# A change to a kernel

A Trainium2 kernel in Tile for eight cores. Each change is traced through the code before it is run; then its result is given, and at the end why.

## The reference

~~~python
import numpy as np
import jax
import jax.numpy as jnp
def _softmax(x, axis=-1):
    return jax.nn.softmax(x, axis=axis)
def _gelu(x):
    return jax.nn.gelu(x, approximate=True)
def _silu(x):
    return jax.nn.silu(x)
def _sigmoid(x):
    return jax.nn.sigmoid(x)
def _layernorm(x, axis=-1, eps=1e-05):
    m = jnp.mean(x, axis=axis, keepdims=True)
    v = jnp.var(x, axis=axis, keepdims=True)
    return (x - m) / jnp.sqrt(v + eps)
def _scatter_add(tgt, idx, src, axis=0):
    return tgt.at[idx].add(src)
def _segment_sum(src, seg, n):
    return jax.ops.segment_sum(src, seg, n)
kernel_name = 'mk_adj_resnorm_d2_adj_r2_9cea06'
def setup_float32(seed: int=0):
    np.random.seed(seed)
    _w = jnp.asarray
    def _rec_inputs():
        import jax
        import jax.numpy as jnp
        _gk = jax.random.key(0)
        x = -9.806e-05 + 1 * jax.random.normal(jax.random.fold_in(_gk, 1), (4096, 128), jnp.float32)
        _w = (1.0 + jnp.arange(4096, dtype=jnp.float32)) ** (-0.5)
        _w = _w / _w.mean()
        _pij = jnp.clip(0.000976562 * _w[:, None] * _w[None, :], 0.0, 1.0)
        _a = jax.random.uniform(jax.random.fold_in(_gk, 2), (4096, 4096)) < _pij
        _a = jnp.logical_or(_a, jnp.eye(4096, dtype=bool))
        _af = _a.astype(jnp.float32)
        _af = _af * jax.random.uniform(jax.random.fold_in(_gk, 3), (4096, 4096), jnp.float32, 0.05, 1)
        adj = _af
        return (x, adj)
    x, adj = _rec_inputs()
    def _L0_gnn_setup():
        import jax, jax.numpy as jnp
        import numpy as np
        def _lap_mul(A, x):
            d = 1.0 / jnp.sqrt(jnp.sum(A, axis=-1))
            return d[:, None] * (A @ (d[:, None] * x))
        key = jax.random.key(0)
        k1, k2, k3, k4, k5, k6 = jax.random.split(key, 6)
        N, D_IN, D_OUT = (2048, 128, 128)
        x = jax.random.normal(k1, (N, D_IN), dtype=jnp.float32)
        A = jax.random.uniform(k2, (N, N), dtype=jnp.float32)
        s1 = 1.0 / np.sqrt(D_IN)
        W1 = jax.random.uniform(k3, (D_IN, D_OUT), minval=-s1, maxval=s1, dtype=jnp.float32)
        b1 = jax.random.uniform(k4, (D_OUT,), minval=-s1, maxval=s1, dtype=jnp.float32)
        W2 = jax.random.uniform(k5, (D_IN, D_OUT), minval=-s1, maxval=s1, dtype=jnp.float32)
        b2 = jax.random.uniform(k6, (D_OUT,), minval=-s1, maxval=s1, dtype=jnp.float32)
        return {'x': x, 'A': A, 'W1': W1, 'b1': b1, 'W2': W2, 'b2': b2, 'sigma': 1, 'k': 4}
    _L0_gnn_all = _L0_gnn_setup()
    _L0_gnn_in = {k: v for k, v in _L0_gnn_all.items() if k in ('W1', 'b1', 'W2', 'b2')}
    del _L0_gnn_all
    def _L1_gnn_setup():
        import jax, jax.numpy as jnp
        import numpy as np
        N = 4096
        D = 128
        key = jax.random.key(0)
        kx, ka, kw1, kw2 = jax.random.split(key, 4)
        x = jax.random.normal(kx, (N, D), dtype=jnp.float32)
        A = jax.random.uniform(ka, (N, N), dtype=jnp.float32)
        s = 0.05
        W1 = jax.random.normal(kw1, (D, D), dtype=jnp.float32) * s
        b1 = jnp.zeros((D,), dtype=jnp.float32)
        W2 = jax.random.normal(kw2, (D, D), dtype=jnp.float32) * s
        b2 = jnp.zeros((D,), dtype=jnp.float32)
        return {'x': x, 'A': A, 'W1': W1, 'b1': b1, 'W2': W2, 'b2': b2}
    _L1_gnn_all = _L1_gnn_setup()
    _L1_gnn_in = {k: v for k, v in _L1_gnn_all.items() if k in ('W1', 'b1', 'W2', 'b2')}
    del _L1_gnn_all
    return {'x': x, 'adj': adj, 'L0_gnn_W1': _L0_gnn_in['W1'], 'L0_gnn_b1': _L0_gnn_in['b1'], 'L0_gnn_W2': _L0_gnn_in['W2'], 'L0_gnn_b2': _L0_gnn_in['b2'], 'L1_gnn_W1': _L1_gnn_in['W1'], 'L1_gnn_b1': _L1_gnn_in['b1'], 'L1_gnn_W2': _L1_gnn_in['W2'], 'L1_gnn_b2': _L1_gnn_in['b2']}
def reference_float32(x, adj, L0_gnn_W1, L0_gnn_b1, L0_gnn_W2, L0_gnn_b2, L1_gnn_W1, L1_gnn_b1, L1_gnn_W2, L1_gnn_b2):
    import jax
    import jax.numpy as jnp
    def _L0_gnn_ref(x, A, W1, b1, W2, b2, sigma, k):
        import jax, jax.numpy as jnp
        import numpy as np
        def _lap_mul(A, x):
            d = 1.0 / jnp.sqrt(jnp.sum(A, axis=-1))
            return d[:, None] * (A @ (d[:, None] * x))
        z = _lap_mul(A, x) @ W1 + b1
        z = jax.nn.leaky_relu(z, negative_slope=0.1)
        sq = jnp.sum(z * z, axis=-1)
        d2 = sq[:, None] + sq[None, :] - 2.0 * (z @ z.T)
        d2 = jnp.maximum(d2, 0.0)
        S = jnp.sqrt(d2 + 1e-10)
        S = jnp.exp(-S / (2.0 * sigma))
        order = jnp.argsort(-S, axis=-1)
        ranks = jnp.argsort(order, axis=-1)
        S = jnp.where(ranks < k, S, 0.0)
        A2 = S + A
        out = _lap_mul(A2, x) @ W2 + b2
        return out
    def _L1_gnn_ref(x, A, W1, b1, W2, b2):
        import jax, jax.numpy as jnp
        import numpy as np
        N = 4096
        D = 128
        h = jax.nn.relu(jnp.matmul(A, jnp.matmul(x, W1)) + b1)
        h = jax.nn.relu(jnp.matmul(A, jnp.matmul(h, W2)) + b2)
        return h
    x = _layernorm(x + _L0_gnn_ref(x, adj, L0_gnn_W1, L0_gnn_b1, L0_gnn_W2, L0_gnn_b2, 1, 4), axis=-1)
    x = _layernorm(x + _L1_gnn_ref(x, adj, L1_gnn_W1, L1_gnn_b1, L1_gnn_W2, L1_gnn_b2), axis=-1)
    return x
_drawn_inputs = setup_float32
def setup_float32(seed=0):
    import zlib
    import numpy as np
    out = dict(_drawn_inputs(seed))
    spreads = {'L1_gnn_b1': (0.0, 0.1), 'L1_gnn_b2': (0.0, 0.1)}
    factors = {}
    for name, (base, spread) in spreads.items():
        noise = np.random.default_rng([zlib.crc32(name.encode()), seed]).standard_normal(out[name].shape)
        drawn = base * np.exp(spread * noise) if base else spread * noise
        out[name] = jnp.asarray(drawn.astype(out[name].dtype))
    for name, factor in factors.items():
        out[name] = (out[name] * factor).astype(out[name].dtype)
    return out
def setup_inputs():
    return {k: jnp.asarray(v).astype(jnp.bfloat16) for k, v in setup_float32(0).items()}
def reference(**inputs):
    out = reference_float32(**{k: v.astype(jnp.float32) for k, v in inputs.items()})
    return jax.tree.map(lambda v: v.astype(jnp.bfloat16), out)
~~~

## The kernel

This version passes the check below.

~~~python
from concourse import mybir, bass
F32 = mybir.dt.float32
BF = mybir.dt.bfloat16
F16 = mybir.dt.float16
I32 = mybir.dt.int32
U32 = mybir.dt.uint32
ACTF = mybir.ActivationFunctionType
ALU = mybir.AluOpType
AX = mybir.AxisListType
BETA = 2.0 ** -10
def input_shard_spec():
    s = (("core_a", "core_b", "hbm"), None)
    return {"x": s, "adj": s}
def kernel(tc, ins, outs):
    nc = tc.nc
    out = outs[0]
    te, ve, se, ge = nc.tensor, nc.vector, nc.scalar, nc.gpsimd
    with tc.sbuf_pool(name="sb", bufs=1) as sb, tc.psum_pool(name="ps", bufs=1) as pp, tc.tile_pool(
        name="dr", bufs=1, space=bass.MemoryType.DRAM
    ) as dr:
        A = sb.tile([128, 3, 4096], BF, name="A")
        AT = sb.tile([128, 8, 4, 512], BF, name="AT")
        xs = sb.tile([128, 4, 128], BF, name="xs")
        wts = {k: sb.tile([128, 128], BF, name=k) for k in ("L0_gnn_W1", "L0_gnn_W2", "L1_gnn_W1", "L1_gnn_W2")}
        Y1 = sb.tile([128, 4, 8, 128], F16, name="Y1")
        Z = sb.tile([128, 4, 8, 128], F16, name="Z")
        R = sb.tile([128, 8, 4, 128], BF, name="R")
        Y2 = sb.tile([128, 4, 8, 129], BF, name="Y2")
        X1 = sb.tile([128, 4, 8, 128], BF, name="X1")
        H2 = sb.tile([128, 4, 8, 128], BF, name="H2")
        FIN = sb.tile([128, 8, 4, 128], BF, name="FIN")
        T = dr.tile([4096, 128], BF, name="T")
        K = [sb.tile([128, 4120], F32, name="K%d" % i) for i in range(2)]
        with tc.collective(
            replica_groups=[list(range(8))],
            shared_outs=[Y1[:], Z[:], R[:], Y2[:], X1[:], H2[:], FIN[:], T[:]],
            sems=30,
        ) as cc, tc.manual_schedule():
            sems = list(cc.sems)
            def bcast(dst, src, pat, acq=None):
                s = sems.pop(0)
                inc = cc.remote_dma_broadcast_einops(dst, src, remote_sem=s, repeat=pat)
                cc.wait_inc(s, inc, acquire=[dst if acq is None else acq])
            def big(dt=F32, n=1024):
                return pp.tile([128, 1024 if dt == F32 else 2048], dt, name="big", tag="big", bufs=3)
            def misc(dt=F32, n=512):
                return big(dt)
            def acc(dt=F32):
                return pp.tile([128, 512 if dt == F32 else 1024], dt, name="acc", tag="acc", bufs=2)
            xv = ins["x"][:, :].rearrange("(p t) f -> p t f", p=128)
            av = ins["adj"][:, :].rearrange("(p t) j -> p t j", p=128)
            se.preload_act_table_set("natural_log_exp_and_others")
            se.dma_start(out=xs[:], in_=xv)
            brow = {k: sb.tile([1, 128], BF, name=k + "r") for k in ("L0_gnn_b1", "L0_gnn_b2", "L1_gnn_b2")}
            b1c0 = sb.tile([128, 1], BF, name="b1c0")
            for k in ("L0_gnn_W1", "L0_gnn_W2"):
                se.dma_start(out=wts[k][:], in_=ins[k][:, :])
            for k in brow:
                se.dma_start(out=brow[k][:], in_=ins[k][:].unsqueeze(0))
            pieces = [(t, h * 2048, 2048) for t in range(3) for h in range(2)] + [(3, q * 1024, 1024) for q in range(4)]
            def At(t, c0):
                if t == 3:
                    return A[:, 1, c0:c0 + 1024]
                return A[:, t, c0:c0 + 2048]
            def load(eng, *idx):
                for i in idx:
                    t, c0, n = pieces[i]
                    eng.dma_start(out=At(t, c0), in_=av[:, t, c0:c0 + n])
            load(nc.sync, 0, 1, 2, 3, 4)
            def load_rest():
                nc.sync.dma_start(out=b1c0[:], in_=ins["L1_gnn_b1"][:].unsqueeze(1))
                for k in ("L1_gnn_W1", "L1_gnn_W2"):
                    nc.sync.dma_start(out=wts[k][:], in_=ins[k][:, :])
            zero = sb.tile([128, 512], BF, name="zero")
            ve.memset(zero[:], 0.0)
            onesb = sb.tile([128, 128], BF, name="onesb")
            ve.memset(onesb[:], 1.0)
            def warm(n):
                junkp = misc()
                for _ in range(n):
                    te.matmul(junkp[:, 0:512], lhsT=zero[:, 0:128], rhs=zero[:], start=True, stop=True)
            warm(9)
            dif = sb.tile([128, 128], I32, name="dif")
            ge.iota(dif[:], pattern=[[1, 128]], base=0, channel_multiplier=-1)
            idb = sb.tile([128, 128], BF, name="idb")
            ve.tensor_scalar(idb[:], dif[:], 0.0, None, ALU.is_equal)
            idh = sb.tile([128, 128], F16, name="idh")
            ve.tensor_copy(out=idh[:], in_=idb[:])
            negb = sb.tile([128, 128], BF, name="negb")
            ve.memset(negb[:], -1.0)
            ve.memset(R[:], 0.0)
            eps5 = sb.tile([128, 1], F32, name="eps5")
            ve.memset(eps5[:], 1e-5)
            iop = sb.tile([128, 1], I32, name="iop")
            ge.iota(iop[:], pattern=[[0, 1]], base=0, channel_multiplier=1)
            iopf = sb.tile([128, 1], F32, name="iopf")
            ioh = sb.tile([128, 32], I32, name="ioh")
            ge.iota(ioh[:], pattern=[[1, 4], [512, 8]], base=0, channel_multiplier=0)
            iohf = sb.tile([128, 32], F16, name="iohf")
            for i in range(2):
                ge.iota(K[i][:, 0:4096].bitcast(U32), pattern=[[1, 4], [512, 8], [4, 128]], base=0,
                        channel_multiplier=0)
            xT = sb.tile([128, 512], BF, name="xT")
            xw1 = sb.tile([128, 4, 128], F32, name="xw1")
            xw2 = sb.tile([128, 4, 129], BF, name="xw2")
            xb = sb.tile([128, 4, 128], F32, name="xb")
            b1c = sb.tile([128, 1], F32, name="b1c")
            b2k = sb.tile([128, 128], BF, name="b2k")
            def xside1():
                m = misc(BF, 1024)
                for t in range(4):
                    te.transpose(m[:, t * 128:(t + 1) * 128], xs[:, t, :], idb[:])
                ve.tensor_copy(out=xT[:], in_=m[:, 0:512])
            def xside2():
                m = misc()
                for t in range(4):
                    te.matmul(m[:, t * 128:(t + 1) * 128], lhsT=xT[:, t * 128:(t + 1) * 128], rhs=wts["L0_gnn_W1"][:],
                              start=(t == 0), stop=(t == 3), skip_group_check=True)
                ve.tensor_copy(out=xw1[:].rearrange("p t f -> p (t f)"), in_=m[:, 0:512])
            def xside2b():
                m = big()
                for t in range(4):
                    te.matmul(m[:, t * 128:(t + 1) * 128], lhsT=xT[:, t * 128:(t + 1) * 128], rhs=wts["L0_gnn_W2"][:],
                              start=(t == 0), stop=(t == 3), skip_group_check=True)
                return m
            def xside2c(m):
                ve.tensor_copy(out=xw2[:, :, 0:128], in_=m[:, 0:512].rearrange("p (t f) -> p t f", t=4))
                ge.memset(xw2[:, :, 128], 1.0)
            mbs = sb.tile([128, 384], F32, name="mbs")
            def xside3():
                m = misc()
                for i, k in enumerate(("L0_gnn_b1", "L0_gnn_b2", "L1_gnn_b2")):
                    te.matmul(m[:, i * 128:(i + 1) * 128], lhsT=onesb[0:1, :], rhs=brow[k][:], start=(i == 0),
                              stop=(i == 2), skip_group_check=True)
                return m
            def xside4():
                for t in range(4):
                    ve.tensor_tensor(xb[:, t, :], mbs[:, 128:256], xs[:, t, :], ALU.add)
                ve.tensor_scalar(b2k[:], mbs[:, 256:384], 1.0 / 128, None, ALU.mult)
                ve.tensor_copy(out=iopf[:], in_=iop[:])
                ve.tensor_scalar(iohf[:], ioh[:], -1792.0, None, ALU.add)
                ve.tensor_copy(out=b1c[:], in_=b1c0[:])
            deg = sb.tile([128, 4], F32, name="deg")
            degp = sb.tile([128, 3, 2], F32, name="degp")
            ld = sb.tile([128, 4], F32, name="ld")
            d = sb.tile([128, 4], F32, name="d")
            y1 = sb.tile([128, 4, 128], F16, name="y1")
            def piece(t, c0, n, mid=None):
                ptt = big(BF, 2048)
                for q in range(n // 128):
                    a, tj = q // 4, q % 4
                    te.transpose(ptt[:, q * 128:(q + 1) * 128], At(t, c0)[:, a * 512 + tj:a * 512 + 512:4], idb[:])
                def evac(eng, a, m):
                    o = AT[:, c0 // 512 + a:c0 // 512 + a + m, :, t * 128:(t + 1) * 128]
                    i = ptt[:, a * 512:(a + m) * 512].rearrange("p (a b c) -> p a b c", a=m, b=4)
                    if eng is se:
                        se.activation(out=o, in_=i, func=ACTF.Copy)
                    else:
                        ve.tensor_copy(out=o, in_=i)
                for a in range(0, n // 512, 2):
                    evac(ve, a, 2)
                    if a == 0 and mid is not None:
                        mid()
            def accum(t, c0, n):
                junk = sb.tile([128, 2048], BF, name="junk", tag="junk", bufs=1)
                se.activation(out=junk[:], in_=At(t, c0), func=ACTF.Copy,
                              accum_out=degp[:, t, c0 // 2048:c0 // 2048 + 1])
            def degree(t):
                if t < 3:
                    se.activation(out=ld[:, t:t + 1], in_=degp[:, t, 0:1], func=ACTF.Ln, bias=degp[:, t, 1:2])
                else:
                    pd = misc()
                    for r in range(8):
                        for tj in range(4):
                            te.matmul(pd[:, 0:1], lhsT=AT[:, r, tj, t * 128:(t + 1) * 128], rhs=onesb[:, 0:1],
                                      start=(r == 0 and tj == 0), stop=(r == 7 and tj == 3))
                    se.activation(out=ld[:, t:t + 1], in_=pd[:, 0:1], func=ACTF.Ln)
                se.activation(out=d[:, t:t + 1], in_=ld[:, t:t + 1], func=ACTF.Exp, scale=-0.5)
                se.activation(out=y1[:, t, :], in_=xw1[:, t, :], func=ACTF.Copy, scale=d[:, t:t + 1])
                bcast(Y1[:, t, :, :], y1[:, t, :], "R p f -> S p R f")
                if t < 3:
                    ge.tensor_tensor(deg[:, t:t + 1], degp[:, t, 0:1], degp[:, t, 1:2], ALU.add)
                else:
                    ve.tensor_copy(out=deg[:, t:t + 1], in_=pd[:, 0:1])
            a1 = [acc(), acc()]
            def reg(a, t):
                return a[t % 2][:, (t // 2) * 128:(t // 2 + 1) * 128]
            def lap(a, Y, t, tj, start=False, stop=False, rs=range(8)):
                for r in rs:
                    te.matmul(a(t), lhsT=AT[:, r, tj, t * 128:(t + 1) * 128],
                              rhs=Y[:, tj, r, 0:128], start=start and r == 0, stop=stop and r == 7,
                              skip_group_check=True)
            def lap1(t, tj, rs=range(8)):
                lap(lambda t: reg(a1, t), Y1, t, tj, start=(tj == 0 and t < 2), stop=(tj == 3), rs=rs)
            xside1()
            accum(*pieces[0])
            accum(*pieces[1])
            piece(*pieces[0], mid=xside2)
            degree(0)
            load(se, 5)
            piece(*pieces[1])
            accum(*pieces[2])
            piece(*pieces[2])
            accum(*pieces[3])
            mb = xside3()
            piece(*pieces[3])
            ve.tensor_copy(out=mbs[:], in_=mb[:, 0:384])
            load(nc.sync, 6, 7, 8, 9)
            load_rest()
            degree(1)
            accum(*pieces[4])
            piece(*pieces[4])
            lap1(0, 0)
            lap1(1, 0)
            m2 = xside2b()
            xside2c(m2)
            accum(*pieces[5])
            piece(*pieces[5])
            degree(2)
            piece(*pieces[6])
            lap1(2, 0)
            piece(*pieces[7])
            lap1(0, 1)
            piece(*pieces[8])
            lap1(1, 1)
            piece(*pieces[9])
            lap1(2, 1)
            degree(3)
            lap1(3, 0)
            lap1(3, 1)
            bcast(T[:, :].rearrange("(r p t) f -> r p t f", r=8, t=4), xw2[:, :, 0:128], "R p t f -> S R p t f", T[:, :])
            xside4()
            for t in range(4):
                lap1(t, 2)
            zv = sb.tile([128, 4, 128], F32, name="zv")
            zn = sb.tile([128, 4, 128], F16, name="zn")
            zT = sb.tile([128, 4, 128], F16, name="zT")
            z2 = sb.tile([128, 4, 128], F16, name="z2")
            sq = sb.tile([128, 4], F32, name="sq")
            hm = sb.tile([128, 4, 3], BF, name="hm")
            r1 = sb.tile([128, 4], F32, name="r1")
            rT = sb.tile([3, 4, 128], BF, name="rT")
            cs = sb.tile([128, 4], F32, name="cs")
            al = sb.tile([128, 4], F32, name="al")
            nb = sb.tile([128, 4], F32, name="nb")
            ncs = sb.tile([128, 4], F32, name="ncs")
            def z_v(t):
                c = slice(t, t + 1)
                ve.scalar_tensor_tensor(zv[:, t, :], reg(a1, t), d[:, c], mbs[:, 0:128], ALU.mult, ALU.add)
            def z_n(t):
                ve.scalar_tensor_tensor(zn[:, t, :], zv[:, t, :], 0.1, zv[:, t, :], ALU.mult, ALU.max)
                junk = sb.tile([128, 128], F32, name="zsq", tag="zsq", bufs=2)
                se.activation(out=junk[:], in_=zn[:, t, :], func=ACTF.Square, accum_out=sq[:, t:t + 1])
            def z_t(t):
                zp[t] = acc(F16) if t == 3 else misc(F16)
                te.transpose(zp[t][:, 0:128], zn[:, t, :], idh[:])
            def sq_split(a, b, i, eng=ve):
                c = slice(a, b)
                if i == 0:
                    eng.tensor_copy(out=hm[:, c, 0], in_=sq[:, c])
                elif i == 1:
                    eng.tensor_tensor(r1[:, c], sq[:, c], hm[:, c, 0], ALU.subtract)
                elif i == 2:
                    eng.tensor_copy(out=hm[:, c, 1], in_=r1[:, c])
                else:
                    eng.tensor_tensor(hm[:, c, 2], r1[:, c], hm[:, c, 1], ALU.subtract)
            def sq_t(t):
                pr = acc(BF) if t > 1 else misc(BF)
                te.transpose(pr[0:3, 0:128], hm[:, t, :], idb[:])
                return pr
            def sq_send(t, pr):
                ve.tensor_copy(out=rT[:, t, :], in_=pr[0:3, 0:128])
                bcast(R[0:3, :, t, :], rT[:, t, :], "R p c -> S p R c")
            def key_scale(a, b, i):
                c = slice(a, b)
                if i == 0:
                    ve.tensor_scalar(cs[:, c], sq[:, c], mu[:], 1e-18, ALU.add, ALU.add)
                    ge.tensor_scalar(ncs[:, c], cs[:, c], -1.0, None, ALU.mult)
                elif i == 1:
                    ve.reciprocal(al[:, c], cs[:, c])
                elif i == 2:
                    ve.scalar_tensor_tensor(nb[:, c], al[:, c], -1.0, sq[:, c], ALU.mult, ALU.mult)
                else:
                    ve.tensor_scalar(nb[:, c], nb[:, c], -BETA, None, ALU.add)
            zp = {}
            mu = sb.tile([128, 1], F32, name="mu")
            mj = sb.tile([128, 4], F32, name="mj")
            def z_e(t):
                if t == 3:
                    ve.tensor_copy(out=zT[:, t, :], in_=zp[t][:, 0:128])
                    ve.tensor_scalar(z2[:, t, :], zp[t][:, 0:128], 2.0, None, ALU.mult)
                    return
                se.activation(out=zT[:, t, :], in_=zp[t][:, 0:128], func=ACTF.Copy)
                se.activation(out=z2[:, t, :], in_=zp[t][:, 0:128], func=ACTF.Copy, scale=2.0)
            def z_b(t):
                bcast(Z[:, t, :, :], zT[:, t, :], "R p c -> S p R c")
            def warm_big(n):
                j = big()
                for _ in range(n):
                    te.matmul(j[:, 0:512], lhsT=zero[:, 0:128], rhs=zero[:], start=True, stop=True)
            def sp(t, *ii):
                for i in ii:
                    sq_split(t, t + 1, i)
            def sp(t, *ii):
                for i in ii:
                    sq_split(t, t + 1, i)
            lap1(0, 3)
            z_v(0)
            lap1(1, 3)
            z_n(0)
            z_v(1)
            lap1(2, 3, range(4))
            z_t(0)
            z_e(0)
            z_b(0)
            lap1(2, 3, range(4, 8))
            z_n(1)
            sp(0, 0, 1, 2, 3)
            lap1(3, 3, range(4))
            z_t(1)
            z_e(1)
            z_v(2)
            lap1(3, 3, range(4, 8))
            pr = sq_t(0)
            pm = big()
            te.matmul(pm[:, 0:1], lhsT=onesb[:], rhs=hm[:, 0:1, 0], start=True, stop=True)
            se.activation(out=mu[:], in_=pm[:, 0:1], func=ACTF.Copy, scale=1.0 / (128 * 16))
            for i in range(3):
                sq_split(1, 2, i, ge)
            sq_send(0, pr)
            z_b(1)
            sq_split(1, 2, 3, ge)
            warm_big(1)
            z_n(2)
            key_scale(0, 1, 0)
            z_t(2)
            z_e(2)
            z_v(3)
            key_scale(0, 1, 1)
            z_n(3)
            def z_mid0():
                pr = sq_t(1)
                key_scale(0, 1, 2)
                sq_send(1, pr)
                z_b(2)
                key_scale(0, 1, 3)
                sp(2, 0)
            def z_mid1():
                z_t(3)
                sp(2, 1, 2, 3)
                z_e(3)
                for i in range(4):
                    sq_split(3, 4, i, ge)
            def z_mid2():
                pr = sq_t(2)
                sq_send(2, pr)
                z_b(3)
            xg = A[:, 0, 0:2048].rearrange("p (a b c) -> p a b c", a=4, b=4)
            oh = A[:, 0, 2048:4096].rearrange("p (a b c) -> p a b c", a=4, b=4)
            eh = sb.tile([128, 16, 32], F32, name="eh")
            d2 = sb.tile([128, 4], F32, name="d2")
            S = sb.tile([128, 4, 4], F32, name="S")
            y2 = sb.tile([128, 4, 129], BF, name="y2")
            vv, v8 = {}, {}
            lab = sb.tile([128, 16], U32, name="lab")
            lp = sb.tile([128, 16], U32, name="lp")
            lh = sb.tile([128, 16], U32, name="lh")
            lpf = sb.tile([128, 16], BF, name="lpf")
            lhf = sb.tile([128, 16], F16, name="lhf")
            s1 = sb.tile([128, 4, 4], F32, name="s1")
            ls = sb.tile([128, 4, 4], F32, name="ls")
            sr = sb.tile([128, 4, 4], F32, name="sr")
            ss = sb.tile([128, 4], F32, name="ss")
            l2 = sb.tile([128, 4], F32, name="l2")
            def gram(t, tj, mid=None):
                k16 = K[t % 2][:].bitcast(F16)
                g = big()
                for e in range(2):
                    te.matmul(g[:, e * 512:(e + 1) * 512], lhsT=z2[:, t, :],
                              rhs=Z[:, tj, 4 * e:4 * e + 4, :].rearrange("p a b -> p (a b)"), start=True, stop=False)
                if mid is not None:
                    mid()
                for e in range(2):
                    te.matmul(g[:, e * 512:(e + 1) * 512], lhsT=negb[:], rhs=R[:, 4 * e:4 * e + 4, tj, :], start=False,
                              stop=True)
                se.activation(out=k16[:, tj * 2048 + 1:(tj + 1) * 2048:2], in_=g[:], func=ACTF.Identity,
                              bias=nb[:, t:t + 1], scale=al[:, t:t + 1])
            def gmax(t, tj):
                k = K[t % 2]
                if tj < 3:
                    ve.max(out=k[:, 4096 + 8 * tj:4104 + 8 * tj], in_=k[:, tj * 1024:(tj + 1) * 1024])
                else:
                    v8[t] = sb.tile([128, 8], F32, name="v8", tag="v8", bufs=2)
                    ve.max(out=v8[t][:], in_=k[:, 3072:4120])
            nhalf = sb.tile([128, 4], F32, name="nhalf")
            ge.memset(nhalf[:], -0.5)
            def post_lab(t):
                ve.tensor_scalar(lab[:, 4 * t:4 * t + 4], v8[t][:].bitcast(U32)[:, 0:4], 0xFFF, None, ALU.bitwise_and)
            def post_s(t, eng):
                eng.tensor_scalar(s1[:, t, :], v8[t][:].bitcast(F16)[:, 1:8:2], BETA, ncs[:, t:t + 1], ALU.add, ALU.mult)
                eng.tensor_scalar(s1[:, t, :], s1[:, t, :], 0.0, 1e-10, ALU.max, ALU.add)
            def dsum(t):
                ge.tensor_tensor(l2[:, t:t + 1], ss[:, t:t + 1], deg[:, t:t + 1], ALU.add)
                ge.tensor_tensor(d2[:, t:t + 1], l2[:, t:t + 1], nhalf[:, 0:1], ALU.pow)
            def gather(t, ks=range(4)):
                for k in ks:
                    ge.indirect_dma_start(out=xg[:, t, k, :], out_offset=None, in_=T[:, :],
                                          in_offset=bass.IndirectOffsetOnAxis(ap=lab[:, 4 * t + k:4 * t + k + 1], axis=0))
            def pa(t, i):
                c = slice(t, t + 1)
                if i == 0:
                    se.activation(out=ls[:, t, :], in_=s1[:, t, :], func=ACTF.Ln)
                elif i == 1:
                    se.activation(out=sr[:, t, :], in_=ls[:, t, :], func=ACTF.Exp, scale=0.5)
                elif i == 2:
                    se.activation(out=S[:, t, :], in_=sr[:, t, :], func=ACTF.Exp, scale=-0.5, accum_out=ss[:, c])
                elif i == 3:
                    se.activation(out=l2[:, c], in_=ss[:, c], func=ACTF.Ln, bias=deg[:, c])
                elif i == 4:
                    se.activation(out=d2[:, c], in_=l2[:, c], func=ACTF.Exp, scale=-0.5)
            def send_y2(t, eng):
                if eng is se:
                    se.activation(out=y2[:, t, :], in_=xw2[:, t, :], func=ACTF.Copy, scale=d2[:, t:t + 1])
                else:
                    eng.tensor_scalar(y2[:, t, :], xw2[:, t, :], d2[:, t:t + 1], None, ALU.mult)
                bcast(Y2[:, t, :, :], y2[:, t, :], "R p f -> S p R f")
            a2 = [acc(), acc()]
            todo2 = [(tj, t, r) for tj in range(3) for t in range(4) for r in range(8)]
            def lap2(n):
                for tj, t, r in todo2[:n]:
                    te.matmul(reg(a2, t), lhsT=AT[:, r, tj, t * 128:(t + 1) * 128], rhs=Y2[:, tj, r, 0:128],
                              start=(tj == 0 and r == 0 and t < 2), stop=False, skip_group_check=True)
                del todo2[:n]
            seq = [(0, 0), (0, 1), (0, 2), (1, 0), (0, 3), (1, 1), (1, 2), (2, 0), (1, 3), (2, 1), (2, 2), (3, 0),
                   (2, 3), (3, 1), (3, 2), (3, 3)]
            for t, c in seq:
                if (t, c) == (0, 0):
                    gram(0, 0, z_mid0)
                    z_mid1()
                    gram(0, 1, z_mid2)
                    pr = sq_t(3)
                    key_scale(1, 4, 0)
                    key_scale(1, 4, 1)
                elif (t, c) != (0, 1):
                    gram(t, c)
                gmax(t, c)
                if (t, c) == (0, 0):
                    sq_send(3, pr)
                    key_scale(1, 4, 2)
                    key_scale(1, 4, 3)
                if t and c == 0:
                    if t > 1:
                        pa(t - 2, 1)
                if c == 2 and t:
                    pa(t - 1, 0)
                    if t == 3:
                        lap2(6)
                if t < 3 and c == 3:
                    if t:
                        pa(t - 1, 2)
                        dsum(t - 1)
                    post_s(t, ge)
                    if t:
                        gather(t - 1, range(3, 4))
                if t and c == 1:
                    post_lab(t - 1)
                    gather(t - 1, range(3))
                    if t > 1:
                        send_y2(t - 2, ve)
                    if t == 3:
                        lap2(3)
            for i in range(1, 5):
                pa(2, i)
            gather(2, range(3, 4))
            ve.tensor_scalar(s1[:, 3, :], v8[3][:].bitcast(F16)[:, 1:8:2], BETA, ncs[:, 3:4], ALU.add, ALU.mult)
            send_y2(2, ve)
            ve.tensor_scalar(s1[:, 3, :], s1[:, 3, :], 0.0, 1e-10, ALU.max, ALU.add)
            post_lab(3)
            for i in range(5):
                pa(3, i)
            se.preload_act_table_set("abs_reciprocal_sqrt_and_small")
            lap2(47)
            ve.tensor_scalar(lp[:], lab[:], 2, 127, ALU.logical_shift_right, ALU.bitwise_and)
            ve.tensor_scalar(lh[:], lab[:], 0xE03, None, ALU.bitwise_and)
            ve.tensor_copy(out=lpf[:], in_=lp[:])
            ve.tensor_scalar(lhf[:], lh[:], -1792.0, None, ALU.add)
            def one_hot(t):
                m = misc(BF, 1024)
                for k in range(4):
                    te.transpose(m[:, k * 128:(k + 1) * 128], lpf[:, 4 * t + k:4 * t + k + 1].broadcast_to([128, 128]),
                                 idb[:])
                ve.tensor_scalar(oh[:, t, :, :].rearrange("p k i -> p (k i)"), m[:, 0:512], iopf[:], None, ALU.is_equal)
            one_hot(0)
            lap2(8)
            send_y2(3, ve)
            gather(3)
            one_hot(1)
            one_hot(2)
            lap2(4)
            one_hot(3)
            lap2(12)
            ve.tensor_tensor(eh[:], iohf[:].unsqueeze(1).broadcast_to([128, 16, 32]),
                             lhf[:].unsqueeze(2).broadcast_to([128, 16, 32]), ALU.is_equal)
            wm = sb.tile([128, 16, 32], F32, name="wm")
            w = sb.tile([128, 16], F32, name="w")
            ml = [misc(), misc()]
            for q in range(16):
                te.matmul(ml[q // 8][:, q % 8 * 32:(q % 8 + 1) * 32], lhsT=oh[:, q // 4, q % 4, :], rhs=Y2[:, :, :, 128],
                          start=(q % 8 == 0), stop=(q % 8 == 7), skip_group_check=True)
            dws = A[:, 1, 0:2048].rearrange("p (a b) -> p a b", a=16)
            rt = sb.tile([128, 4, 128], F32, name="rt")
            x1 = sb.tile([128, 4, 128], BF, name="x1")
            x1f = sb.tile([128, 4, 128], F32, name="x1f")
            st = sb.tile([128, 4, 6], F32, name="st")
            mv = sb.tile([128, 4, 2], F32, name="mv")
            rstd = sb.tile([128, 4], F32, name="rstd")
            def w_q(*qs):
                for q in qs:
                    ve.tensor_tensor_reduce(out=wm[:, q, :], in0=ml[q // 8][:, q % 8 * 32:(q % 8 + 1) * 32],
                                            in1=eh[:, q, :], scale=S[:, q // 4, q % 4:q % 4 + 1], scalar=0.0,
                                            op0=ALU.mult, op1=ALU.add, accum_out=w[:, q:q + 1])
            def w_d(q, eng):
                if eng is se:
                    se.activation(out=dws[:, q, :], in_=idb[:], func=ACTF.Copy, scale=w[:, q:q + 1])
                else:
                    eng.tensor_scalar(dws[:, q, :], idb[:], w[:, q:q + 1], None, ALU.mult)
            def mmj(t):
                for r in range(8):
                    te.matmul(reg(a2, t), lhsT=AT[:, r, 3, t * 128:(t + 1) * 128], rhs=Y2[:, 3, r, 0:128],
                              start=False, stop=False, skip_group_check=True)
            def mm2(t):
                for k in range(4):
                    te.matmul(reg(a2, t), lhsT=dws[:, 4 * t + k, :], rhs=xg[:, t, k, :], start=False,
                              stop=(t > 1 and k == 3), skip_group_check=True)
            def ln_r(t):
                ve.scalar_tensor_tensor(rt[:, t, :], reg(a2, t), d2[:, t:t + 1], xb[:, t, :], ALU.mult, ALU.add)
            def ln_s(t):
                ve.bn_stats(st[:, t, :], rt[:, t, :])
            def ln_g(t):
                ve.bn_aggr(mv[:, t, :], st[:, t, :])
                se.activation(out=rstd[:, t:t + 1], in_=mv[:, t, 1:2], func=ACTF.Abs_reciprocal_sqrt, bias=eps5[:])
            def ln_b(t):
                ve.tensor_scalar(x1[:, t, :], rt[:, t, :], mv[:, t, 0:1], rstd[:, t:t + 1], ALU.subtract, ALU.mult)
                bcast(X1[:, t, :, :], x1[:, t, :], "R p f -> S p R f")
            mmj(0)
            mmj(1)
            lap2(8)
            w_q(0, 1, 2, 3)
            w_d(0, ve)
            w_d(3, se)
            w_d(1, ve)
            w_d(2, ve)
            mm2(0)
            w_q(4, 5, 6, 7)
            w_d(4, ve)
            w_d(6, se)
            w_d(7, se)
            w_d(5, ve)
            ln_r(0)
            mm2(1)
            w_q(8)
            ln_s(0)
            w_q(9)
            ln_g(0)
            w_q(10)
            ln_r(1)
            ln_b(0)
            w_q(11)
            ln_s(1)
            w_d(8, ve)
            ln_g(1)
            w_d(10, se)
            w_d(11, se)
            w_d(9, ve)
            lap2(8)
            mmj(2)
            mmj(3)
            mm2(2)
            ln_b(1)
            w_q(12, 13, 14, 15)
            w_d(14, se)
            w_d(15, se)
            w_d(12, ve)
            ln_r(2)
            w_d(13, ve)
            a3 = {1: big(), 0: big()}
            def lapT(a, Y, t, tj):
                for r in range(8):
                    te.matmul(a[t][:, 0:128], lhsT=Y[:, tj, r, :],
                              rhs=AT[:, r, tj, t * 128:(t + 1) * 128], start=(tj == 0 and r == 0), stop=(tj == 3 and r == 7),
                              skip_group_check=True)
            lapT(a3, X1, 0, 0)
            mm2(3)
            ln_s(2)
            ln_g(2)
            ln_b(2)
            ln_r(3)
            ln_s(3)
            lapT(a3, X1, 1, 0)
            ln_g(3)
            ln_b(3)
            for t in range(4):
                ve.tensor_scalar(x1f[:, t, :], rt[:, t, :], mv[:, t, 0:1], rstd[:, t:t + 1], ALU.subtract, ALU.mult)
            a3[2], a3[3] = acc(), acc()
            a3b = sb.tile([128, 512], BF, name="a3b")
            hT = sb.tile([128, 512], BF, name="hT")
            h2 = sb.tile([128, 4, 128], BF, name="h2")
            ph = big()
            ph1, ph2 = ph[:, 0:512], a3[0][:, 512:1024]
            def h_a(t):
                c = slice(t * 128, (t + 1) * 128)
                ve.tensor_copy(out=a3b[:, c], in_=a3[t][:, 0:128])
            def h_b(t):
                c = slice(t * 128, (t + 1) * 128)
                te.matmul(ph1[:, c], lhsT=wts["L1_gnn_W1"][:], rhs=a3b[:, c], start=(t == 0), stop=(t == 3),
                          skip_group_check=True)
                se.activation(out=hT[:, c], in_=ph1[:, c], func=ACTF.Relu, bias=b1c[:])
            def h_c(t):
                c = slice(t * 128, (t + 1) * 128)
                te.matmul(ph2[:, c], lhsT=hT[:, c], rhs=wts["L1_gnn_W2"][:], start=(t == 0), stop=(t == 3),
                          skip_group_check=True)
                ve.tensor_copy(out=h2[:, t, :], in_=ph2[:, c])
                bcast(H2[:, t, :, :], h2[:, t, :], "R p f -> S p R f")
            for tj in range(3):
                for t in range(3):
                    if tj or t == 2:
                        lapT(a3, X1, t, tj)
            lapT(a3, X1, 0, 3)
            h_a(0)
            lapT(a3, X1, 1, 3)
            h_a(1)
            h_b(0)
            lapT(a3, X1, 2, 3)
            h_a(2)
            h_c(0)
            h_b(1)
            lapT(a3, X1, 3, 0)
            h_c(1)
            h_b(2)
            lapT(a3, X1, 3, 1)
            h_c(2)
            lapT(a3, X1, 3, 2)
            lapT(a3, X1, 3, 3)
            h_a(3)
            a4 = [big(), acc(), acc(), big()]
            def lap4(t, tj):
                if tj == 0:
                    te.matmul(a4[t][:, 0:128], lhsT=onesb[:], rhs=b2k[:], start=True, stop=False,
                              skip_group_check=True)
                lap(lambda t: a4[t][:, 0:128], H2, t, tj, stop=(tj == 3))
            ro = sb.tile([128, 4, 128], F32, name="ro")
            fo = sb.tile([128, 4, 128], BF, name="fo")
            st2 = sb.tile([128, 4, 6], F32, name="st2")
            mv2 = sb.tile([128, 4, 2], F32, name="mv2")
            rstd2 = sb.tile([128, 4], F32, name="rstd2")
            ov = out[:, :].rearrange("(r p t) f -> p r t f", r=8, t=4)
            def fin_r(t):
                ve.scalar_tensor_tensor(ro[:, t, :], a4[t][:, 0:128], 0.0, x1f[:, t, :], ALU.max, ALU.add)
            def fin_s(t):
                ve.bn_stats(st2[:, t, :], ro[:, t, :])
            def fin_g(t):
                ve.bn_aggr(mv2[:, t, :], st2[:, t, :])
                se.activation(out=rstd2[:, t:t + 1], in_=mv2[:, t, 1:2], func=ACTF.Abs_reciprocal_sqrt, bias=eps5[:])
            def fin_f(t):
                ve.tensor_scalar(fo[:, t, :], ro[:, t, :], mv2[:, t, 0:1], rstd2[:, t:t + 1], ALU.subtract, ALU.mult)
            def fin_send(t, n):
                bcast(FIN[:, :, t:t + n, :], fo[:, t:t + n, :], "R p t f -> S p R t f")
            def fin_out(t):
                nc.sync.dma_start(out=ov[:, :, t:t + 2, :], in_=FIN[:, :, t:t + 2, :])
            lap4(0, 0)
            h_b(3)
            lap4(1, 0)
            h_c(3)
            for tj in range(1, 3):
                for t in range(2):
                    lap4(t, tj)
            lap4(0, 3)
            fin_r(0)
            fin_s(0)
            fin_g(0)
            lap4(1, 3)
            fin_r(1)
            fin_s(1)
            fin_g(1)
            fin_f(0)
            fin_send(0, 1)
            fin_f(1)
            fin_send(1, 1)
            fin_out(0)
            for t in range(2, 4):
                for tj in range(4):
                    lap4(t, tj)
                fin_r(t)
                fin_s(t)
                fin_g(t)
                fin_f(t)
                fin_send(t, 1)
            fin_out(2)
~~~

## The check

Each version is built for the chip and then run in the instruction-level simulator with its race detector on. The run must end, and the outputs must be finite and agree with the reference within bounds. A version can fail by a data race, a semaphore race, a deadlock, NaN or inf, wrong values, a read of memory that it has not written, or a refusal by the build. The simulator fills memory that was never written with NaN and refuses most reads of bytes that still belong to an earlier tile. Tile gives a tile its slot at its first write; tiles of one tag take their slots in the order in which the code first writes them, while other ready work may be reordered; a deadlock over slots is found when the kernel is built.

## Change 1, to the kernel above

~~~diff
--- before.py
+++ after.py
@@ -425,12 +425,31 @@
                     eng.tensor_scalar(y2[:, t, :], xw2[:, t, :], d2[:, t:t + 1], None, ALU.mult)
                 bcast(Y2[:, t, :, :], y2[:, t, :], "R p f -> S p R f")
             a2 = [acc(), acc()]
-            todo2 = [(tj, t, r) for tj in range(3) for t in range(4) for r in range(8)]
+            todo2 = [(tj, t, r) for tj in range(3) for t in (0, 1, 3, 2) for r in range(8)]
             def lap2(n):
                 for tj, t, r in todo2[:n]:
                     te.matmul(reg(a2, t), lhsT=AT[:, r, tj, t * 128:(t + 1) * 128], rhs=Y2[:, tj, r, 0:128],
                               start=(tj == 0 and r == 0 and t < 2), stop=False, skip_group_check=True)
                 del todo2[:n]
+            def idx(a, b, *ii):
+                c = slice(4 * a, 4 * b)
+                for i in ii:
+                    if i == 0:
+                        ve.tensor_scalar(lp[:, c], lab[:, c], 2, 127, ALU.logical_shift_right, ALU.bitwise_and)
+                    elif i == 1:
+                        ve.tensor_copy(out=lpf[:, c], in_=lp[:, c])
+                    elif i == 2:
+                        ve.tensor_scalar(lh[:, c], lab[:, c], 0xE03, None, ALU.bitwise_and)
+                    else:
+                        ve.tensor_scalar(lhf[:, c], lh[:, c], -1792.0, None, ALU.add)
+            def oh_t(t):
+                m = misc(BF, 1024)
+                for k in range(4):
+                    te.transpose(m[:, k * 128:(k + 1) * 128], lpf[:, 4 * t + k:4 * t + k + 1].broadcast_to([128, 128]),
+                                 idb[:])
+                return m
+            def oh_e(t, m):
+                ve.tensor_scalar(oh[:, t, :, :].rearrange("p k i -> p (k i)"), m[:, 0:512], iopf[:], None, ALU.is_equal)
             seq = [(0, 0), (0, 1), (0, 2), (1, 0), (0, 3), (1, 1), (1, 2), (2, 0), (1, 3), (2, 1), (2, 2), (3, 0),
                    (2, 3), (3, 1), (3, 2), (3, 3)]
             for t, c in seq:
@@ -443,6 +462,10 @@
                     key_scale(1, 4, 1)
                 elif (t, c) != (0, 1):
                     gram(t, c)
+                if (t, c) == (3, 3):
+                    idx(0, 3, 0, 1)
+                    lap2(23)
+                    om = [oh_t(0)]
                 gmax(t, c)
                 if (t, c) == (0, 0):
                     sq_send(3, pr)
@@ -479,34 +502,35 @@
             for i in range(5):
                 pa(3, i)
             se.preload_act_table_set("abs_reciprocal_sqrt_and_small")
-            lap2(47)
-            ve.tensor_scalar(lp[:], lab[:], 2, 127, ALU.logical_shift_right, ALU.bitwise_and)
-            ve.tensor_scalar(lh[:], lab[:], 0xE03, None, ALU.bitwise_and)
-            ve.tensor_copy(out=lpf[:], in_=lp[:])
-            ve.tensor_scalar(lhf[:], lh[:], -1792.0, None, ALU.add)
-            def one_hot(t):
-                m = misc(BF, 1024)
-                for k in range(4):
-                    te.transpose(m[:, k * 128:(k + 1) * 128], lpf[:, 4 * t + k:4 * t + k + 1].broadcast_to([128, 128]),
-                                 idb[:])
-                ve.tensor_scalar(oh[:, t, :, :].rearrange("p k i -> p (k i)"), m[:, 0:512], iopf[:], None, ALU.is_equal)
-            one_hot(0)
-            lap2(8)
+            lap2(12)
+            om.append(oh_t(1))
+            lap2(6)
+            om.append(oh_t(2))
+            lap2(6)
+            idx(3, 4, 0)
+            idx(0, 3, 2)
+            idx(3, 4, 1, 2)
+            oh_e(0, om[0])
+            oh_e(1, om[1])
+            om.append(oh_t(3))
             send_y2(3, ve)
             gather(3)
-            one_hot(1)
-            one_hot(2)
-            lap2(4)
-            one_hot(3)
-            lap2(12)
+            lap2(8)
+            oh_e(2, om[2])
+            oh_e(3, om[3])
+            lap2(16)
+            idx(0, 4, 3)
             ve.tensor_tensor(eh[:], iohf[:].unsqueeze(1).broadcast_to([128, 16, 32]),
                              lhf[:].unsqueeze(2).broadcast_to([128, 16, 32]), ALU.is_equal)
             wm = sb.tile([128, 16, 32], F32, name="wm")
+            w0 = sb.tile([128, 8], F32, name="w0")
             w = sb.tile([128, 16], F32, name="w")
             ml = [misc(), misc()]
-            for q in range(16):
-                te.matmul(ml[q // 8][:, q % 8 * 32:(q % 8 + 1) * 32], lhsT=oh[:, q // 4, q % 4, :], rhs=Y2[:, :, :, 128],
-                          start=(q % 8 == 0), stop=(q % 8 == 7), skip_group_check=True)
+            def look(h):
+                for q in range(8 * h, 8 * h + 8):
+                    te.matmul(ml[h][:, q % 8 * 32:(q % 8 + 1) * 32], lhsT=oh[:, q // 4, q % 4, :], rhs=Y2[:, :, :, 128],
+                              start=(q % 8 == 0), stop=(q % 8 == 7), skip_group_check=True)
+            look(0)
             dws = A[:, 1, 0:2048].rearrange("p (a b) -> p a b", a=16)
             rt = sb.tile([128, 4, 128], F32, name="rt")
             x1 = sb.tile([128, 4, 128], BF, name="x1")
@@ -542,47 +566,46 @@
             def ln_b(t):
                 ve.tensor_scalar(x1[:, t, :], rt[:, t, :], mv[:, t, 0:1], rstd[:, t:t + 1], ALU.subtract, ALU.mult)
                 bcast(X1[:, t, :, :], x1[:, t, :], "R p f -> S p R f")
+            w_q(0, 1, 2, 3)
+            look(1)
             mmj(0)
             mmj(1)
-            lap2(8)
-            w_q(0, 1, 2, 3)
+            w_d(1, se)
+            w_d(3, se)
             w_d(0, ve)
-            w_d(3, se)
-            w_d(1, ve)
             w_d(2, ve)
             mm2(0)
             w_q(4, 5, 6, 7)
-            w_d(4, ve)
+            w_d(4, se)
+            w_d(5, se)
             w_d(6, se)
-            w_d(7, se)
-            w_d(5, ve)
             ln_r(0)
+            w_d(7, ve)
+            lap2(8)
             mm2(1)
-            w_q(8)
             ln_s(0)
-            w_q(9)
             ln_g(0)
-            w_q(10)
+            ve.tensor_tensor(wm[:, 8:16, :], ml[1][:, 0:256].rearrange("p (a b) -> p a b", a=8), eh[:, 8:16, :], ALU.mult)
+            ln_b(0)
             ln_r(1)
-            ln_b(0)
-            w_q(11)
+            ve.tensor_reduce(w0[:], wm[:, 8:16, :], AX.X, ALU.add)
             ln_s(1)
-            w_d(8, ve)
+            ve.tensor_tensor(w[:, 8:16], w0[:], S[:, 2:4, :].rearrange("p a b -> p (a b)"), ALU.mult)
             ln_g(1)
-            w_d(10, se)
-            w_d(11, se)
-            w_d(9, ve)
             lap2(8)
             mmj(2)
             mmj(3)
+            w_d(10, se)
+            w_d(11, se)
+            w_d(8, ve)
+            w_d(9, ve)
             mm2(2)
             ln_b(1)
-            w_q(12, 13, 14, 15)
             w_d(14, se)
             w_d(15, se)
             w_d(12, ve)
+            w_d(13, ve)
             ln_r(2)
-            w_d(13, ve)
             a3 = {1: big(), 0: big()}
             def lapT(a, Y, t, tj):
                 for r in range(8):
~~~

### Trace

1. The hunks in order.
- `todo2` now walks t as (0, 1, 3, 2), touching `a2` (tag `acc`), `AT` and `Y2`.
- New helpers: `idx` (column slices of `lab`, `lp`, `lh`, `lpf`, `lhf`), `oh_t` (a `big` PSUM tile), `oh_e` (writes `oh`, a view of `A`).
- At (3, 3), after its `gram` and before `gmax`: `idx(0, 3, 0, 1)`, `lap2(23)`, `om = [oh_t(0)]`.
- The index and one-hot block after the loop is split into interleaved pieces; `lap2` counts change.
- `w0` [128, 8] F32 is new; the 16 lookups become `look(0)` and `look(1)`.
- The tail reorders `w_q`, `w_d`, `lap2`, `mmj`, and replaces `w_q(8..15)` by a product, a reduce and a product.

2. Does `lap2` still run every term? Before the (3, 3) insert, seq gives `lap2(3)` at (3, 1) and `lap2(6)` at (3, 2): 9. Then 23 makes 32, 12 makes 44, 6 and 6 make 56, 8 makes 64, 16 makes 80, 8 and 8 make 96. The list has 3·4·8 = 96. The 32nd item is the end of tj=0, the 64th the end of tj=1, items 64–79 are tj=2 for t=0 and t=1, 80–87 are t=3, 88–95 are t=2.

3. Does the new t order break accumulation? `reg` puts t=0 and 2 in `a2[0]` columns 0:128 and 128:256, and t=1 and 3 in `a2[1]`. `start` is raised only at tj=0, r=0, t<2, so at item 0 and item 8. Item 16 is now t=3, in `a2[1]`, whose bits item 8 cleared; it overwrites, then accumulates. Item 24 is t=2 in `a2[0]`, cleared by item 0. The Trainium skill's PSUM page allows exactly this: one clearing matmul per bank, later groups on disjoint columns. First writes remain `a2[0]` then `a2[1]`, so the `acc` slot order stands.

4. Are the sums complete when read? `ln_r(0)` follows items 0–79, `mmj(0)` and `mm2(0)`: all of t=0. `ln_r(1)` follows `mmj(1)` and `mm2(1)`. `ln_r(2)` follows the last `lap2(8)` (t=2), `mmj(2)`, `mm2(2)`. `ln_r(3)` follows items 80–87, `mmj(3)`, `mm2(3)`. Complete.

5. Does a PE write meet a vector read in one bank? While `ln_r(0)` reads `a2[0]`, the next PE work is `lap2(8)` for t=3 and `mm2(1)`, both in `a2[1]`. The later t=2 items hit `a2[0]`, and `mmj(3)` hits `a2[1]` after `ln_r(1)`; these are same-tile accesses that Tile orders by semaphore. `ml[0]` and `ml[1]` are separate 4 KiB tiles, so `look(1)` beside `w_q(0..3)` shares no bank.

6. Who writes `lpf` before `oh_t(0)`? `idx(0, 3, 0, 1)` fills `lp` and `lpf` columns 0:12 from `lab` 0:12. `post_lab(0)`, `post_lab(1)` and `post_lab(2)` ran at (1, 1), (2, 1) and (3, 1); the last precedes (3, 3). `oh_t(1)` and `oh_t(2)` read columns 4:8 and 8:12, filled. `oh_t(3)` reads 12:16, filled by `idx(3, 4, 0)` and then `idx(3, 4, 1, 2)`, after `post_lab(3)`. `lh` gets 0:12 and 12:16 before `idx(0, 4, 3)` makes all of `lhf`; `eh` comes after that. The integers stay exact: 0..127 in bf16, −1792..1795 in fp16.

7. Can the `big` slots deadlock? Three slots. First-write order: g(3, 1), g(3, 2), g(3, 3), om0, om1, om2, om3, ml0, ml1, then `a3[0]`. om0, om1, om2 wait for ScalarE reads of the three grams, all already queued. om3 needs om0's slot: `oh_e(0)` precedes `om.append(oh_t(3))` and needs only om0. ml0 needs om1, released by `oh_e(1)`; ml1 needs om2, released by `oh_e(2)`, before `look(1)`. `a3[0]` needs om3 (`oh_e(3)`), and `a3[1]` needs ml0, whose last reader is `w_q(7)`. `ph` needs ml1, whose last reader is now the `tensor_tensor` on `wm[:, 8:16, :]`. Each release precedes its consumer.

8. Can the cores wait on each other? The PE at (3, 3) needs `Y2[:, 0]`, sent by `send_y2(0)` at (2, 1) everywhere. `lap2(12)`, ahead of `oh_t(1)`, needs tj=1, sent at (3, 1). `send_y2(3)` on VectorE waits behind `oh_e(1)`, thus behind tj=1 terms only; tj=2 terms come from `lap2(16)`, after `send_y2(2)`. `look(0)` reads column 128 of all four tj, so it needs every core's `send_y2(3)`, none of which sits behind a lookup. No cycle. The broadcasts keep their number (29 of 30 semaphores) and order.

9. Is the lookup split right? `look(0)` takes q 0–7, `oh` rows 0 and 1, from `oh_e(0)` and `oh_e(1)`. `look(1)` takes q 8–15, from `oh_e(2)` and `oh_e(3)`, both earlier. Start falls on q 0 and 8, stop on 7 and 15, as `h` selects the tile.

10. Does the replaced weight calculation agree? Before: sum over 32 of `ml·eh·S`. Now `wm[:, 8:16, :]` = `ml[1][:, 0:256]` viewed 8×32, times `eh[:, 8:16, :]`; reduced on X into `w0` [128, 8]; times `S[:, 2:4, :]` flattened to 8 contiguous values, index 4·(t−2)+k, matching q−8. All fp32; one PSUM input beside one SBUF input is legal on VectorE, and free-axis reduction is what that engine does. `S[:, 3]` comes from `pa(3, 2)`, long before. `AX` is defined at the top. The positional order (out, in, axis, op) of `tensor_reduce` is not shown elsewhere in the kernel; a small residual doubt.

11. Does each `w_d` follow its `w`? 0–3 follow `w_q(0..3)`; 4–7 follow `w_q(4..7)`; 8–15 follow the product into `w[:, 8:16]`. Each index 0–15 appears once, and each group of four precedes its `mm2`. On VectorE, `ln_r(0)` stands before `w_d(7, ve)`, but needs only `mm2(0)`, which uses `dws` 0–3; `mm2(1)` then needs `w_d(7)`. No loop.

12. Do `oh` writes clash with old data? `oh` is `A[:, 0, 2048:4096]`, whose adjacency half was last used by `piece` and `accum` at the start; `xg` holds the other half. `w0` adds 32 bytes to a total of about 190 KiB against roughly 208 KiB, so space is no concern.

13. Weighing: nothing found breaks order, slots, counts or values. The riskiest new access is om3's slot taken from om0, closed by `oh_e(0, om[0])` standing before `om.append(oh_t(3))`; next is the t=3 accumulation before t=2, closed by item 8's `start`. What doubt remains lies in the call form of `tensor_reduce`. The forecast is that the version passes.

Verdict before the run: it passes the check (chance of passing: 90 in 100).

### Result

The version passed the check.

## Why change 1 passed

A near version gave wrong values:

~~~text
AssertionError: relative error 4.135408e-02 > 2e-2
assert 0.04135407504492661 < 0.02
~~~

From that version to this one:

~~~diff
--- before.py
+++ after.py
@@ -567,7 +567,4 @@
                 ve.tensor_scalar(x1[:, t, :], rt[:, t, :], mv[:, t, 0:1], rstd[:, t:t + 1], ALU.subtract, ALU.mult)
                 bcast(X1[:, t, :, :], x1[:, t, :], "R p f -> S p R f")
-            mmj(0)
-            mmj(1)
-            lap2(8)
             w_q(0, 1, 2, 3)
             look(1)
~~~

The change moves work on the PSUM sums, so the easiest break is a neighbour term run twice or not at all. `mmj(t)` adds the tj=3 products of `AT` and `Y2` into `reg(a2, t)` with `start=False`. The Trainium skill's PSUM page states that a matmul without the clearing flag adds where the bit is set, so a second `mmj` call doubles those terms and nothing refuses it. Here `mmj(0)`, `mmj(1)`, `mmj(2)` and `mmj(3)` each stand once, before `ln_r` of the same t.

The near version kept the old `mmj(0)`, `mmj(1)` and `lap2(8)` ahead of `w_q(0, 1, 2, 3)` while the moved calls stood after `look(1)`. Rows t=0 and t=1 therefore got tj=3 twice: finite values, relative error 4.135408e-02 above 2e-2. The spare `lap2(8)` was harmless: `del todo2[:n]` consumes the list, so after 88 and 96 items the third call finds it empty. `mmj` has no such list; only its single call site protects it.

The new order (0, 1, 3, 2) is sound, since items 0 and 8 still clear `a2[0]` and `a2[1]` first. The rule comes from the code and the PSUM page; the message shows only wrong values.

On a chip. No chip run of this version is shown, and a pass in the simulator leaves that open.

The trace in hindsight. Steps 2 and 4 decided it, but only in part. Step 2 recounts correctly: 9, 32, 44, 50, 56, 64, 80, 88, 96. Step 4 ends "Complete" on presence alone; it never counts that each `mmj` call stands once, the count that the near version breaks, while step 11 made that count for `w_d`.

Step 8 is false in "behind tj=1 terms only": items 0–43 precede `oh_t(1)` on the PE, so tj=0 stands there as well; the conclusion holds.

Step 12's "about 190 KiB" was not added up. The pass settles step 10's doubt about the argument order of `tensor_reduce`, and shows that the build found no deadlock over the slots of step 7.

To carry over. When accumulating matmul calls are moved in a kernel, count every call site of each helper for exactly one run per term; a helper that consumes a list guards itself against a repeat, though not against an omission; one that takes only an index guards against neither.
